# A change to a kernel

A Trainium2 kernel in raw Bass for eight cores. Each change is traced through the code before it is run; then its result is given, and at the end why.

## The inputs

From the reference program:

~~~python
kernel_name = 'mk_seq_postln_d1_jaxref_1024_b21275'
def setup_inputs(seed: int = 0):
    np.random.seed(seed)
    _w = jnp.asarray
    def _L0_attn_setup():
        import jax, jax.numpy as jnp
        import numpy as np
        B, S, D, K = (4, 4096, 1024, 64)
        key = jax.random.key(seed)
        kx, kq, kk, kv, ko = jax.random.split(key, 5)
        scale = 1.0 / np.sqrt(D)
        return {'x': jax.random.normal(kx, (B, S, D), dtype=jnp.float32), 'Wq': jax.random.uniform(kq, (K, D), dtype=jnp.float32, minval=-scale, maxval=scale), 'Wk': jax.random.uniform(kk, (K, D), dtype=jnp.float32, minval=-scale, maxval=scale), 'Wv': jax.random.uniform(kv, (K, D), dtype=jnp.float32, minval=-scale, maxval=scale), 'Wo': jax.random.uniform(ko, (D, K), dtype=jnp.float32, minval=-1.0 / np.sqrt(K), maxval=1.0 / np.sqrt(K))}
    _L0_attn_in = _L0_attn_setup()
    def _L0_ffn_setup():
        import jax, jax.numpy as jnp
        import numpy as np
        B, S, H, E, K, F = (4, 2048, 1024, 8, 512, 4096)
        key = jax.random.key(seed)
        k0, k1, k2, k3 = jax.random.split(key, 4)
        sc = lambda d: 1.0 / np.sqrt(d).astype(np.float32)
        return {'x': jax.random.normal(k0, (B, S, H), jnp.float32), 'Wg': jax.random.normal(k1, (E, H), jnp.float32) * sc(H), 'W1': jax.random.normal(k2, (E, H, F), jnp.float32) * sc(H), 'b1': jnp.zeros((E, F), jnp.float32), 'W2': jax.random.normal(k3, (E, F, H), jnp.float32) * sc(F), 'b2': jnp.zeros((E, H), jnp.float32)}
    _L0_ffn_in = _L0_ffn_setup()
    _d = {
        "L0_attn_x": _L0_attn_in["x"],
        "L0_attn_Wq": _L0_attn_in["Wq"],
        "L0_attn_Wk": _L0_attn_in["Wk"],
        "L0_attn_Wv": _L0_attn_in["Wv"],
        "L0_attn_Wo": _L0_attn_in["Wo"],
        "L0_ffn_Wg": _L0_ffn_in["Wg"],
        "L0_ffn_W1": _L0_ffn_in["W1"],
        "L0_ffn_b1": _L0_ffn_in["b1"],
        "L0_ffn_W2": _L0_ffn_in["W2"],
        "L0_ffn_b2": _L0_ffn_in["b2"],
    }
    _x0 = _d["L0_attn_x"]
    _d["L0_attn_x"] = jax.random.normal(jax.random.fold_in(jax.random.key(seed), 1), (8, 2048, 1024), dtype=_x0.dtype)
    del _x0
    return _d
~~~

## The kernel

This version passes the check below. Parts that the changes do not touch are left out, as marked.

~~~python
import numpy as np
import ml_dtypes
import concourse.bass as bass
import concourse.mybir as mybir
from concourse.bass_utils import run_bass_kernel_spmd
from contextlib import ExitStack
F32 = mybir.dt.float32
BF16 = mybir.dt.bfloat16
I32 = mybir.dt.int32
AF = mybir.ActivationFunctionType
ALU = mybir.AluOpType
IOA = bass.IndirectOffsetOnAxis
AX = mybir.AxisListType.X
S = 2048
D = 1024
HT = 8
E = 8
F = 4096
FT = 32
QD = 64
KSEL = 512
NCH = S // 128
NG = 4
NS = KSEL // 128
EPS = 1e-5
# ... lines 26 to 31 left out
AM_OFF = [0, 512, 896, 1152]
# ... lines 33 to 42 left out
def build_program():
    nc = bass.Bass("TRN2", target_bir_lowering=False)
    def din(name, shape, dt=F32):
        return nc.dram_tensor(name, shape, dt, kind="ExternalInput").ap()
    x_d = din("x", [S, D])
    xT_d = din("xT", [NG, 128, HT * 512])
    wkvq_d = din("wkvq", [128, HT * 192])
    woN_d = din("woN", [128, HT * QD])
    woT_d = din("woT", [QD, D])
    wg_d = din("wg", [128, HT * 32])
    w1_d = din("w1", [E, 8, 128, 4096])
    w2_d = din("w2", [E, 2, 4, 128, 4096])
# ... lines 55 to 61 stand in the diff
    x1bf = nc.dram_tensor("x1bf", [S, D], BF16, kind="Internal").ap()
    with ExitStack() as st_:
        def sb(name, shape, dt=F32):
            return st_.enter_context(nc.sbuf_tensor(name, shape, dt))
        def sem(name):
            return st_.enter_context(nc.semaphore(name))
        big0 = sb("big0", [128, FT * 512], BF16)
        ring = sb("ring", [128, RING, 4096], BF16)
        exT2 = [sb(f"exT{i}", [128, HT * KSEL], BF16) for i in range(2)]
# ... lines 71 to 75 left out
        slot = [ring[:, i, :].rearrange("p (j f) -> p j f", j=HT) for i in range(RING)]
        xTf = [big0[:, 8192 * i:8192 * (i + 1)].bitcast(F32).rearrange(
            "p (k t) -> p k t", k=HT) for i in range(2)]
        xTb = [exT2[i][:].rearrange("p (k t) -> p k t", k=HT) for i in range(2)]
        def two_slots(i):
            return ring[:, i:i + 2, :].rearrange("p s f -> p (s f)").bitcast(F32)
        xn = [outsb[:]] + [two_slots(i).rearrange("p (c d) -> p c d", d=D)
# ... lines 83 to 85 left out
        xsel = [t.bitcast(F32).rearrange("p (c d) -> p c d", d=D)
                for t in (exg[:].rearrange("p s d -> p (s d)"), exT2[0][:])]
        pre_f = two_slots(6)
# ... lines 89 to 95 stand in the diff
        Qb = [pre_b[0:QD, 2048 + 512 * i:2560 + 512 * i] for i in range(2)]
        woT_b = pre_b[0:QD, 3072:4096]
        pick_f = pick_a[:].rearrange("p c t -> p (c t)").bitcast(F32)
        exp_k = pick_f[0:QD, 0:512]
        exp_q = pick_f[0:QD, 512:1024]
        pre_g = two_slots(4)
        num_f = pre_g[0:QD + 1, 0:512]
        wg_f = pre_g[:, 512:768].rearrange("p (k e) -> p k e", k=HT)
        wg_c = pre_g[:, 768:1024].rearrange("p (k e) -> p k e", k=HT)
        mean_w = pre_g[:, 1024:1152]
        pre_h = pre_g[:, 1152:2560].bitcast(BF16)
        amb = pre_h[:, 0:1280]
        num_b = pre_h[0:QD, 1280:1792]
        kvt = pre_h[:, 1792:2312].rearrange("p (c m) -> p c m", c=4)
        sq_scr = sb("sq_scr", [128, D], BF16)
        state_f = sb("state_f", [QD, QD + 1])
        kv_b = sb("kv_b", [QD, QD + 1], BF16)
        wg_s = sb("wg_s", [128, 32])
        wg_m = sb("wg_m", [128, 32])
        gw_e = sb("gw_e", [QD + 1, 9])
# ... lines 116 to 119 left out
        rden = sb("rden", [128, NCH])
# ... lines 121 to 127 left out
        sums = sb("sums", [128, NCH, 2])
        ssq = sb("ssq", [128, NCH])
        mean1 = sb("mean1", [128, NCH])
        msq1 = sb("msq1", [128, NCH])
        var1 = sb("var1", [128, NCH])
        ln1 = sb("ln1", [128, NCH])
        rstd1 = sb("rstd1", [128, NCH])
# ... lines 135 to 141 left out
        ge = sq_scr[:, 0:896].rearrange("p (k t) -> p k t", k=7)
# ... lines 143 to 155 left out
        gsum = sb("gsum", [128, NS])
        G2 = [sb(f"G{i}", [128, NS]) for i in range(2)]
        idx2 = [sb(f"idx{i}", [128, NS], I32) for i in range(2)]
# ... lines 159 to 165 stand in the diff
        same = cb[:, 640:768]
# ... lines 167 to 176 stand in the diff
        rstd2 = sb("rstd2", [128, NCH])
        shift2 = sb("shift2", [128, NCH])
        fin = e_sb[:].rearrange("p c e -> p (c e)")
        fin_st = fin[:, 0:48].rearrange("p (s v) -> p s v", s=NS)
        fin_mv = fin[:, 48:56].rearrange("p (s v) -> p s v", s=NS)
        fin_ln = fin[:, 56:60]
        fin_rstd = fin[:, 60:64]
        fin_shift = fin[:, 64:68]
# ... lines 185 to 200 stand in the diff
        s_woTb = sem("s_woTb")
        s_wgs = sem("s_wgs")
        s_wgm = sem("s_wgm")
        s_wgc = sem("s_wgc")
# ... lines 205 to 210 stand in the diff
        s_exp = sem("s_exp")
        s_vb = sem("s_vb")
        s_part = sem("s_part")
        s_feat = sem("s_feat")
        s_kvt = sem("s_kvt")
        s_kvts = sem("s_kvts")
        s_am = sem("s_am")
        s_amb = sem("s_amb")
# ... lines 219 to 222 left out
        s_kvs = sem("s_kvs")
        s_gd = sem("s_gd")
        s_lgx = sem("s_lgx")
        s_del = sem("s_del")
        s_x1p = sem("s_x1p")
        s_sq = sem("s_sq")
        s_var = sem("s_var")
        s_ln = sem("s_ln")
        s_rstd = sem("s_rstd")
# ... lines 232 to 274 left out
        def _(sync):
            def load_xT(g):
                if g >= 2:
                    sync.wait_ge(s_gx, g - 1)
                sync.dma_start(out=xTf[g % 2].rearrange("p k t -> p (k t)"),
                               in_=xT_d[g]).then_inc(s_xT[g], 16)
            def load_xn(g):
                sync.dma_start(
# ... lines 283 to 291 stand in the diff
            load_xT(3)
            load_xn(2)
            load_xn(3)
            for g in range(NG):
                sync.wait_ge(s_norm, 4 * (g + 1))
                sync.dma_start(
                    out=x1acc[512 * g:512 * (g + 1), :].rearrange("(c p) d -> p c d", p=128),
                    in_=xn[g]).then_inc(s_x1st, 16)
# ... lines 300 to 311 left out
        def _(gpsimd):
            def wload(gi):
                e, k = divmod(gi, NPC)
                if gi >= RING:
                    gpsimd.wait_ge(s_tffn, piece_done(gi - RING))
                src = w1_d[e, k] if k < 8 else w2_d[e, (k - 8) // 4, (k - 8) % 4]
                gpsimd.dma_start(out=ring[:, gi % RING, :],
                                 in_=src).then_inc(s_wld[gi % RING], 16)
# ... lines 320 to 333 left out
            def scatter_adds(e):
# ... lines 335 to 337 left out
                for sN in range(NS):
                    gpsimd.indirect_dma_start(
                        x1acc, IOA(idx2[e % 2][:, sN:sN + 1], 0),
                        outsb[:, sN, :], None,
                        compute_op=ALU.add,
                    ).then_inc(s_gsc, 16)
            gpsimd.wait_ge(s_woT, 16)
# ... lines 345 to 351 stand in the diff
                                         rstd1[:, c:c + 1], nmr1[:, c:c + 1],
                                         ALU.mult, ALU.add).then_inc(s_norm, 1)
                gpsimd.wait_ge(s_norm, 4 * (g + 1))
# ... lines 355 to 365 stand in the diff
            wload(7)
            gpsimd.wait_ge(s_x1st, 16 * NG)
            for gi in range(8, RING):
                wload(gi)
            for gi in range(RING, E * NPC):
                e, k = divmod(gi - RING, NPC)
                wload(gi)
# ... lines 373 to 390 left out
                    out_d, IOA(idx2[(E - 1) % 2][:, sN:sN + 1], 0),
                    outsb[:, sN, :], None,
                ).then_inc(s_fout, 16)
# ... lines 394 to 470 stand in the diff
                                       amb[:, AM_OFF[j]:AM_OFF[j] + n],
# ... lines 472 to 500 stand in the diff
            for r in range(ROUNDS):
                tensor.wait_ge(s_cnt, r + 1)
                tensor.matmul(bank[3][:, 0:8], same, cnt[:],
# ... lines 504 to 509 left out
            tensor.transpose(bank[2][:, 0:128], slot_t, identf).then_inc(s_slotT, 1)
            def t_dispatch(e):
                tensor.wait_ge(s_pick, e + 1)
                for c in range(NCH):
                    mm = tensor.matmul(ps_gd, pick_a[:, c, :],
                                       pay[:, c, :, :].rearrange("p s v -> p (s v)"),
                                       start=(c == 0), stop=(c == NCH - 1))
                mm.then_inc(s_disp, 1)
            def t_exT(e, sN):
# ... lines 519 to 525 left out
                mm.then_inc(s_ext, 1)
# ... lines 527 to 529 left out
            for e in range(E):
# ... lines 531 to 533 left out
                for g8 in range(8):
# ... lines 535 to 538 left out
                    for jj in range(4):
# ... lines 540 to 549 left out
                        mm.then_inc(s_tffn, 1)
# ... lines 551 to 553 left out
                for hh in range(2):
                    for q in range(4):
# ... lines 556 to 559 left out
                        for i in range(NS):
# ... lines 561 to 565 left out
                            for f in range(8):
                                mm = tensor.matmul(PS4[sN][:],
# ... lines 568 to 570 left out
                            if q == 3:
                                mm = tensor.matmul(PS4[sN][:], ones_b[:],
                                                   b2bf2[e % 2][0:1, 512 * hh:512 * (hh + 1)],
                                                   start=False, stop=True)
                                mm.then_inc(s_tffn, 1)
                        if q < 3:
                            mm.then_inc(s_tffn, 1)
# ... lines 578 to 580 left out
        def _(vector):
            vcnt = [0]
            def vg(ins):
# ... lines 584 to 598 stand in the diff
                vector.scalar_tensor_tensor(Qb[g % 2], exp_q, 1.0, bank[1][0:QD, :],
                                            ALU.min, ALU.max).then_inc(s_feat, 1)
            def stats_a(g):
                cs = slice(4 * g, 4 * g + 4)
                vg(vector.tensor_tensor(mean1[:, cs], sums[:, cs, 0], sums[:, cs, 1], ALU.add))
                vg(vector.tensor_scalar_mul(mean1[:, cs], mean1[:, cs], 1.0 / D))
                vg(vector.tensor_tensor(msq1[:, cs], mean1[:, cs], mean1[:, cs], ALU.mult))
                vector.wait_ge(s_sq, 4 * g + 4)
                vector.scalar_tensor_tensor(var1[:, cs], ssq[:, cs], 1.0 / D, msq1[:, cs],
                                            ALU.mult, ALU.subtract).then_inc(s_var, 1)
            def stats_b(g):
                cs = slice(4 * g, 4 * g + 4)
                vector.wait_ge(s_rstd, g + 1)
                vector.scalar_tensor_tensor(nmr1[:, cs], mean1[:, cs], -1.0, rstd1[:, cs],
                                            ALU.mult, ALU.mult).then_inc(s_nmr, 1)
                vg(vector.tensor_tensor(
                    lg[:, cs, :], lgx[:, cs, :],
                    rstd1[:, cs].unsqueeze(2).broadcast_to((128, 4, E)), ALU.mult))
                vg(vector.reduce_max(lmax[:, cs].unsqueeze(2), lg[:, cs, :], AX))
                vector.tensor_tensor(
                    lg[:, cs, :], lg[:, cs, :],
                    lmax[:, cs].unsqueeze(2).broadcast_to((128, 4, E)),
                    ALU.subtract).then_inc(s_lgm, 1)
            def stats_c(g):
                cs = slice(4 * g, 4 * g + 4)
                vector.wait_ge(s_esm, g + 1)
                vg(vector.reduce_sum(esum[:, cs].unsqueeze(2), e_sb[:, cs, :], AX))
                vg(vector.reciprocal(erec[:, cs], esum[:, cs]))
                vector.tensor_tensor(
                    sm_sb[:, cs, :], e_sb[:, cs, :],
                    erec[:, cs].unsqueeze(2).broadcast_to((128, 4, E)),
                    ALU.mult).then_inc(s_sm, 1)
            vector.memset(one_row[:], 1.0)
            vector.memset(ones_b[:], 1.0)
            vector.memset(kbias[:, 0:QD], 1.0)
            vector.memset(kbias[:, QD:128], 0.0)
            vector.memset(kvt[:, :, 128:129], 1.0)
            vector.memset(mean_w, 1.0 / D)
            vg(vector.memset(gw_e[:], 0.0))
            vector.memset(gw_e[QD:QD + 1, 8:9], 1.0)
# ... lines 639 to 679 stand in the diff
                vg(vector.tensor_tensor(
                    gdr[:, cs, :], gd_ps[:, :, 0:E],
# ... lines 682 to 711 stand in the diff
                vg(vector.tensor_tensor(cand[:], thr[:].bitcast(I32).broadcast_to((128, 8)),
                                        step_s[:, r, :], ALU.bitwise_or))
                with nc.allow_low_precision(reason="counts up to 128 are exact in bf16"):
                    for k in range(1, 8):
                        ins = vector.tensor_scalar(ge[:, k - 1, :], prob,
                                                   cand[:, k:k + 1].bitcast(F32), None,
                                                   ALU.is_ge, ALU.add,
                                                   accum_out=cnt[:, k:k + 1])
                ins.then_inc(s_cnt, 1)
                vector.wait_ge(s_sum, r + 1)
                vg(vector.scalar_tensor_tensor(kept[:], bank[3][:, 0:8], float(KSEL),
                                               cand[:].bitcast(F32),
                                               ALU.is_ge, ALU.mult))
                vg(vector.reduce_max(thr[:], kept[:], AX))
            with nc.allow_low_precision(reason="counts up to 128 are exact in bf16"):
                vector.tensor_scalar(gt, prob, thr[:], None, ALU.is_gt, ALU.add,
                                     accum_out=tot[:, 0:1])
                vector.tensor_scalar(eq, prob, thr[:], None, ALU.is_equal, ALU.add,
                                     accum_out=tot[:, 1:2]).then_inc(s_tot, 1)
# ... lines 731 to 742 left out
            vector.scalar_tensor_tensor(slot_t, gt, 4096.0, eq,
                                        ALU.add, ALU.add).then_inc(s_slot, 1)
# ... lines 745 to 755 left out
            def picks(e):
# ... lines 757 to 773 left out
                vector.tensor_tensor(
# ... lines 775 to 777 left out
                    ALU.mult).then_inc(s_pick, 1)
            def slots_of(e):
# ... lines 780 to 783 left out
                vector.scalar_tensor_tensor(idx2[e % 2][:], dg[:, :, 1], 128.0,
                                            dg[:, :, 0], ALU.mult,
                                            ALU.add).then_inc(s_idx, 1)
# ... lines 787 to 790 left out
            for e in range(E - 1):
                picks(e + 1)
                slots_of(e + 1)
                for hh in range(2):
                    for i in range(NS):
# ... lines 796 to 799 left out
                        vector.tensor_scalar(outsb[:, sN, 512 * hh:512 * (hh + 1)],
                                             PS4[sN][:], G2[e % 2][:, sN:sN + 1],
                                             None, ALU.mult).then_inc(s_vffn, 1)
# ... lines 803 to 807 left out
            def shift_of(c):
                vector.wait_ge(s_rstd2, c + 1)
                vector.scalar_tensor_tensor(shift2[:, c:c + 1], mv[:, c, 0:1], -1.0,
                                            rstd2[:, c:c + 1], ALU.mult,
                                            ALU.mult).then_inc(s_shift2, 1)
            def last_half(hh, i):
# ... lines 814 to 817 left out
                vector.scalar_tensor_tensor(outsb[:, sN, hs], PS4[sN][:],
                                            G2[e % 2][:, sN:sN + 1],
                                            xsel[sN // 2][:, sN % 2, hs],
                                            ALU.mult, ALU.add).then_inc(s_vffn, 1)
# ... lines 822 to 840 left out
            for i in range(NS):
# ... lines 842 to 845 left out
                vector.scalar_tensor_tensor(fin_shift[:, sN:sN + 1], fin_mv[:, sN, 0:1], -1.0,
                                            fin_rstd[:, sN:sN + 1], ALU.mult,
# ... lines 848 to 874 stand in the diff
            def parts(g):
# ... lines 876 to 918 stand in the diff
                    scalar.wait_ge(s_ext, NS * e + sN + 1)
                    scalar.activation(
                        exT2[e % 2][:].rearrange("p (k s) -> p k s", k=HT)[
                            :, :, 128 * sN:128 * (sN + 1)],
# ... lines 923 to 929 stand in the diff
                    scalar.activation(h1T(kk), bank[kk % 2][:], AF.Gelu_apprx_tanh,
                                      bias=b1f[:, e, kk:kk + 1]).then_inc(s_affn, 1)
                if e + 1 < E:
                    a_exT(e + 1)
            def rstd_of(c):
                scalar.wait_ge(s_var2, c + 1)
                scalar.activation(lnv[:, c:c + 1], mv[:, c, 1:2], AF.Ln,
                                  bias=C_EPS).then_inc(s_ln2, 1)
                scalar.wait_ge(s_ln2, c + 1)
                scalar.activation(rstd2[:, c:c + 1], lnv[:, c:c + 1], AF.Exp,
                                  scale=-0.5).then_inc(s_rstd2, 1)
            rstd_of(0)
            for c in range(NCH):
# ... lines 943 to 945 left out
                scalar.activation(x2[:, c, :], x2[:, c, :], AF.Identity,
                                  bias=shift2[:, c:c + 1],
                                  scale=rstd2[:, c:c + 1]).then_inc(s_norm2, 1)
            def fin_rstd_of(i):
                sN = S_ORDER[1][i]
                scalar.wait_ge(s_fvar, i + 1)
                scalar.activation(fin_ln[:, sN:sN + 1], fin_mv[:, sN, 1:2], AF.Ln,
                                  bias=C_EPS).then_inc(s_fln, 1)
                scalar.wait_ge(s_fln, i + 1)
                scalar.activation(fin_rstd[:, sN:sN + 1], fin_ln[:, sN:sN + 1], AF.Exp,
                                  scale=-0.5).then_inc(s_frstd, 1)
            for i in range(NS):
# ... lines 958 to 960 left out
                scalar.activation(outsb[:, sN, :], outsb[:, sN, :], AF.Identity,
                                  bias=fin_shift[:, sN:sN + 1],
                                  scale=fin_rstd[:, sN:sN + 1]).then_inc(s_fnorm, 1)
    return nc
def _consts():
    i = np.arange(128)
    bf = ml_dtypes.bfloat16
    triu = (i[:, None] <= i[None, :]).astype(np.float32)
    cmask = np.concatenate([triu, np.ones((128, 384), np.float32)], axis=1)
    same = i[:, None] % E == i[None, :] % E
    before = same & (i[:, None] // E < i[None, :] // E)
    t = i[:, None] + 128 * np.arange(NCH)[None, :]
# ... lines 973 to 981 stand in the diff
def _rows_by_tile(w):
    n, m = w.shape
    return np.ascontiguousarray(
        w.reshape(n // 128, 128, m).transpose(1, 0, 2)).reshape(128, -1)
def _w1_tiles(w1):
    w = np.asarray(w1).reshape(E, 8, 128, 8, 512)
    return np.ascontiguousarray(w.transpose(0, 3, 2, 1, 4)).reshape(E, 8, 128, 4096)
def _w2_tiles(w2):
    w = np.asarray(w2).reshape(E, 4, 8, 128, 2, 512)
    return np.ascontiguousarray(w.transpose(0, 4, 1, 3, 2, 5)).reshape(E, 2, 4, 128, 4096)
def kernel(L0_attn_x, L0_attn_Wq, L0_attn_Wk, L0_attn_Wv, L0_attn_Wo,
           L0_ffn_Wg, L0_ffn_W1, L0_ffn_b1, L0_ffn_W2, L0_ffn_b2):
    x = np.asarray(L0_attn_x)
    B = x.shape[0]
    nc = build_program()
    wk, wv, wq = (np.asarray(w) for w in (L0_attn_Wk, L0_attn_Wv, L0_attn_Wq))
    wo = np.ascontiguousarray(L0_attn_Wo)
    wg = np.zeros((D, 32), np.float32)
# ... lines 1000 to 1018 left out
~~~

## The check

Each version is built for the chip and then run in the instruction-level simulator with its race detector on. The run must end, and the outputs must be finite and agree with the reference within bounds. A version can fail by a data race, a semaphore race, a deadlock, NaN or inf, wrong values, a read of memory that it has not written, or a refusal by the build. The simulator fills memory that was never written with NaN and refuses most reads of bytes that still belong to an earlier tile. The race detector takes semaphore waits and drains, with what follows from them, as order. Queue order serves between TensorE's matmuls and transposes, except in the row-tile case below; on another engine it does not order a compute instruction's write after an earlier compute instruction's read, whatever the distance. It also counts as data races, when nothing orders them, two engines on one PSUM bank and 32-partition quadrant, reads included; two matmuls from different row tiles of one tiling mode into one bank and quadrant; and two Pool instructions in which different Q7 cores both read or both write the same 16 partitions, the cores being counted from each operand's start partition. A wait on an engine's compute instruction covers its earlier compute instructions. Most reads of SBUF or PSUM bytes last written under another tensor's name are refused, padding included.

## Change 1, to the kernel above

~~~diff
--- before.py
+++ after.py
@@ -55,7 +55,7 @@
     b1_d = din("b1", [128, E * FT])
     b2_d = din("b2", [E, D])
     cb_d = din("cb", [128, 1060], BF16)
-    cf_d = din("cf", [128, 138])
+    cf_d = din("cf", [128, 128])
     step_d = din("step", [128, ROUNDS * 8], I32)
     out_d = nc.dram_tensor("out", [S, D], F32, kind="ExternalOutput").ap()
     x1acc = nc.dram_tensor("x1acc", [S, D], F32, kind="Internal").ap()
@@ -89,7 +89,7 @@
         wkvq_f = pre_f[:, 0:1536]
         woT_f = pre_f[0:QD, 1536:2560]
         woN_f = pre_f[:, 2560:3072].rearrange("p (k m) -> p k m", k=HT)
-        part = [pre_f[:, 3072 + 512 * i:3584 + 512 * i] for i in range(2)]
+        part = [pre_f[:, 3072 + 128 * i:3200 + 128 * i] for i in range(2)]
         pre_b = exg[:].rearrange("p s d -> p (s d)")
         wkvq_b = pre_b[:, 0:1536].rearrange("p (k m) -> p k m", k=HT)
         KVb = pre_b[:, 1536:2048]
@@ -159,7 +159,8 @@
         b1f = sb("b1f", [128, E, FT])
         b2bf2 = [sb(f"b2bf{i}", [1, D], BF16) for i in range(2)]
         cb = sb("cb_s", [128, 1060], BF16)
-        cf = sb("cf_s", [128, 138])
+        cf = sb("cf_s", [128, 128])
+        cns = sb("cns", [128, 2])
         step_s = sb("step_s", [128, ROUNDS, 8], I32)
         identb = cb[:, 0:128]
         cmask = cb[:, 128:640]
@@ -167,10 +168,9 @@
         before = cb[:, 768:896]
         ids_sb = cb[:, 896:928].rearrange("p (c t) -> p c t", t=2)
         iota_s = cb[:, 928:1060]
-        identf = cf[:, 0:128]
-        sel32 = cf[:, 128:136]
-        C_EPS = cf[:, 136:137]
-        C_NEG = cf[0:QD, 137:138]
+        identf = cf[:]
+        C_EPS = cns[:, 0:1]
+        C_NEG = cns[0:QD, 1:2]
         half_st = sb("half_st", [128, NCH, 12])
         mv = sb("mv", [128, NCH, 2])
         lnv = sb("lnv", [128, NCH])
@@ -185,16 +185,26 @@
         bank = [st_.enter_context(nc.psum_tensor(f"bank{i}", [128, 512], F32))
                 for i in range(8)]
         kvt_ps = bank[7][:, 0:256].bitcast(BF16)
-        gd_ps = bank[7][:, 256:292].rearrange("p (c e) -> p c e", e=9)
-        xg_ps = bank[7][:, 320:352].rearrange("p (c e) -> p c e", e=E)
+        am_ps = [bank[3][:, 0:512], bank[4][:, 0:384], bank[2][:, 128:384], bank[4][:, 384:512]]
+        gx_ps = bank[2][:, 0:128]
+        st_ps = bank[7][0:QD, 256:256 + QD + 1]
+        xt_ps = bank[1][:, 0:128]
+        xg_ps = xt_ps.rearrange("p (c m) -> p c m", m=32)[:, :, 0:E]
+        gd_ps = bank[1][:, 128:164].rearrange("p (c e) -> p c e", e=9)
+        gw_ps = bank[6][0:QD, 0:8]
+        wm_ps = bank[6][:, 32:64]
         ps_gd = bank[4][:, 0:5 * NS]
         ps_ex = [bank[5][:].bitcast(BF16), bank[6][:].bitcast(BF16)]
         PS4 = [bank[2], bank[3], bank[0], bank[1]]
         s_wkvq = sem("s_wkvq")
         s_xT = [sem(f"s_xT{g}") for g in range(NG)]
+        s_xTh = sem("s_xTh")
+        s_wg = sem("s_wg")
+        s_woN = sem("s_woN")
+        s_step = sem("s_step")
+        s_b1 = sem("s_b1")
         s_xn = [sem(f"s_xn{g}") for g in range(NG)]
         s_cst = sem("s_cst")
-        s_wsm = sem("s_wsm")
         s_woT = sem("s_woT")
         s_init = sem("s_init")
         s_wb = sem("s_wb")
@@ -205,6 +215,7 @@
         s_gw = sem("s_gw")
         s_gwe = sem("s_gwe")
         s_xTb = sem("s_xTb")
+        s_xTc = sem("s_xTc")
         s_kv = sem("s_kv")
         s_q = sem("s_q")
         s_gx = sem("s_gx")
@@ -283,9 +294,19 @@
                     out=xn[g],
                     in_=x_d[512 * g:512 * (g + 1), :].rearrange("(c p) d -> p c d", p=128),
                 ).then_inc(s_xn[g], 16)
+            sync.dma_start(out=wg_f.rearrange("p k e -> p (k e)"),
+                           in_=wg_d).then_inc(s_wg, 16)
             sync.dma_start(out=wkvq_f, in_=wkvq_d).then_inc(s_wkvq, 16)
-            load_xT(0)
+            for h, s_half in ((0, s_xT[0]), (1, s_xTh)):
+                sync.dma_start(
+                    out=xTf[0][:, 4 * h:4 * h + 4, :].rearrange("p k t -> p (k t)"),
+                    in_=xT_d[0, :, 2048 * h:2048 * (h + 1)]).then_inc(s_half, 16)
+            sync.dma_start(out=cb[:], in_=cb_d).then_inc(s_cst, 16)
+            sync.dma_start(out=woN_f.rearrange("p k m -> p (k m)"),
+                           in_=woN_d).then_inc(s_woN, 16)
             load_xT(1)
+            sync.dma_start(out=woT_f, in_=woT_d).then_inc(s_woT, 16)
+            sync.dma_start(out=cf[:], in_=cf_d).then_inc(s_cst, 16)
             load_xn(0)
             load_xT(2)
             load_xn(1)
@@ -345,7 +366,14 @@
             gpsimd.tensor_copy(woT_b, woT_f).then_inc(s_woTb, 1)
             b2load(0)
             b2load(1)
-            for g in range(NG):
+            def cast_hi(g):
+                gpsimd.wait_ge(s_xT[g], 16)
+                gpsimd.wait_ge(s_xTc, g)
+                if g >= 2:
+                    gpsimd.wait_ge(s_q, g - 1)
+                gpsimd.tensor_copy(xTb[g % 2][:, 4:8, :],
+                                   xTf[g % 2][:, 4:8, :]).then_inc(s_xTc, 1)
+            def norm(g):
                 gpsimd.wait_ge(s_nmr, g + 1)
                 for c in range(4 * g, 4 * g + 4):
                     gpsimd.tensor_scalar(xn[g][:, c % 4, :], xn[g][:, c % 4, :],
@@ -355,11 +383,20 @@
                 gpsimd.dma_start(
                     out=x1bf[512 * g:512 * (g + 1), :].rearrange("(c p) d -> p c d", p=128),
                     in_=xn[g]).then_inc(s_x1b, 16)
-                if g == 1:
-                    gpsimd.wait_ge(s_xn[3], 16)
-                if g >= 1:
-                    wload(2 * g - 2)
-                    wload(2 * g - 1)
+            cast_hi(1)
+            cast_hi(2)
+            norm(0)
+            cast_hi(3)
+            norm(1)
+            gpsimd.wait_ge(s_xn[3], 16)
+            wload(0)
+            wload(1)
+            norm(2)
+            wload(2)
+            wload(3)
+            norm(3)
+            wload(4)
+            wload(5)
             gpsimd.wait_ge(s_x1b, 16 * NG)
             gathers(0)
             wload(6)
@@ -394,77 +431,69 @@
             gpsimd.wait_ge(s_fout, 16 * NS)
         @block.tensor
         def _(tensor):
-            def t_kvq(g):
-                xb = xTb[g % 2]
-                tensor.wait_ge(s_xTb, g + 1)
-                if g > 0:
-                    tensor.wait_ge(s_feat, 2 * g - 1)
-                    tensor.wait_ge(s_vb, g)
+            def mm_kv(g, lo, hi):
+                for kt in range(lo, hi):
+                    mm = tensor.matmul(bank[0][:], wkvq_b[:, kt, 0:128], xTb[g % 2][:, kt, :],
+                                       start=False, stop=(kt == HT - 1))
+                return mm
+            def mm_q(g, lo, hi):
+                for kt in range(lo, hi):
+                    mm = tensor.matmul(bank[1][0:QD, :], wkvq_b[:, kt, 128:192],
+                                       xTb[g % 2][:, kt, :],
+                                       start=False, stop=(kt == HT - 1))
+                return mm
+            def bias_kv():
                 tensor.matmul(bank[0][:], kbias[:], one_row[:], start=True, stop=False)
-                for kt in range(HT):
-                    mm = tensor.matmul(bank[0][:], wkvq_b[:, kt, 0:128], xb[:, kt, :],
-                                       start=False, stop=(kt == HT - 1))
-                mm.then_inc(s_kv, 1)
-                if g > 0:
-                    tensor.wait_ge(s_feat, 2 * g)
+            def bias_q():
                 tensor.matmul(bank[1][0:QD, :], ones_b[0:1, 0:QD], one_row[:],
                               start=True, stop=False)
-                for kt in range(HT):
-                    mm = tensor.matmul(bank[1][0:QD, :], wkvq_b[:, kt, 128:192], xb[:, kt, :],
-                                       start=False, stop=(kt == HT - 1))
-                mm.then_inc(s_q, 1)
+            def t_kv(g):
+                tensor.wait_ge(s_feat, 2 * g - 1)
+                tensor.wait_ge(s_vb, g)
+                if g >= 2:
+                    tensor.wait_ge(s_x1p, 4 * (g - 2) + 1)
+                bias_kv()
+                tensor.wait_ge(s_xTb, g + 1)
+                mm_kv(g, 0, 4)
+                tensor.wait_ge(s_xTc, g + 1)
+                mm_kv(g, 4, HT).then_inc(s_kv, 1)
+            def t_q(g):
+                tensor.wait_ge(s_feat, 2 * g)
+                bias_q()
+                mm_q(g, 0, HT).then_inc(s_q, 1)
             def t_gate(g):
                 if g > 0:
                     tensor.wait_ge(s_part, g)
+                    tensor.wait_ge(s_amb, 4 * g)
                 for kt in range(HT):
-                    r = 32 * (kt % 4)
-                    mm = tensor.matmul(bank[2][r:r + 32, :], wg_c[:, kt, :],
-                                       xTf[g % 2][:, kt, :],
-                                       start=(kt < 4), stop=(kt >= 4))
+                    for c in range(4):
+                        mm = tensor.matmul(gx_ps[32 * c:32 * (c + 1), :], wg_c[:, kt, :],
+                                           xTf[g % 2][:, kt, 128 * c:128 * (c + 1)],
+                                           start=(kt == 0), stop=(kt == HT - 1))
                 mm.then_inc(s_gx, 1)
-            tensor.wait_ge(s_init, 1)
-            tensor.wait_ge(s_wb, 1)
-            t_kvq(0)
-            tensor.wait_ge(s_wgs, 1)
-            tensor.matmul(bank[7][:, 0:32], mean_w, wg_s[:],
-                          start=True, stop=True).then_inc(s_wgm, 1)
-            tensor.wait_ge(s_wgc, 1)
-            for kt in range(HT):
-                mm = tensor.matmul(bank[7][0:QD, 64:72], woN_f[:, kt, :], wg_c[:, kt, 0:E],
-                                   start=(kt == 0), stop=(kt == HT - 1))
-            mm.then_inc(s_gw, 1)
-            t_gate(0)
-            for g in range(NG):
+            def t_am(g):
                 tensor.wait_ge(s_feat, 2 * g + 2)
                 tensor.wait_ge(s_vb, g + 1)
+                tensor.wait_ge(s_part, g + 1)
                 if g > 0:
-                    tensor.wait_ge(s_lgx, g)
-                else:
-                    tensor.wait_ge(s_gwe, 1)
-                    tensor.wait_ge(s_cst, 48)
+                    tensor.wait_ge(s_kvs, g)
                 for c in range(4):
                     mm = tensor.transpose(kvt_ps[:, 128 * c:128 * (c + 1)],
                                           KVb[:, 128 * c:128 * (c + 1)], identb)
                 mm.then_inc(s_kvt, 1)
-                if g > 0:
-                    tensor.wait_ge(s_x1p, 4 * g - 1)
                 for j in range(4):
-                    n = 128 * (4 - j)
-                    if j >= 2:
-                        tensor.wait_ge(s_amb, 4 * g + j - 1)
-                    tensor.matmul(bank[3 + j % 2][:, 0:n], KVb[0:QD, 128 * j:128 * (j + 1)],
-                                  Qb[g % 2][:, 128 * j:512],
-                                  start=True, stop=True).then_inc(s_am, 1)
-                if g + 1 < NG:
-                    t_kvq(g + 1)
-                    t_gate(g + 1)
+                    mm = tensor.matmul(am_ps[j], KVb[0:QD, 128 * j:128 * (j + 1)],
+                                       Qb[g % 2][:, 128 * j:512],
+                                       start=True, stop=True)
+                mm.then_inc(s_am, 1)
+            def t_num(g):
                 if g > 0:
                     tensor.wait_ge(s_x1p, 4 * g)
                     tensor.wait_ge(s_kvs, g)
                     tensor.matmul(bank[5][0:QD + 1, :], kv_b[:], Qb[g % 2],
                                   start=True, stop=False)
                 tensor.wait_ge(s_kvts, g + 1)
-                tensor.wait_ge(s_amb, 4 * g + 4)
+                tensor.wait_ge(s_amb, 4 * (g + 1))
                 for j in range(4):
                     n = 128 * (4 - j)
                     mm = tensor.matmul(bank[5][0:QD + 1, 128 * j:512], kvt[:, j, 64:129],
@@ -472,29 +501,72 @@
                                        start=(g == 0 and j == 0), stop=(j == 3))
                 mm.then_inc(s_num, 1)
                 for c in range(4):
-                    mm = tensor.matmul(bank[7][0:QD, 0:QD + 1], kvt[:, c, 0:QD],
+                    mm = tensor.matmul(st_ps, kvt[:, c, 0:QD],
                                        kvt[:, c, 64:129], start=(c == 0), stop=(c == 3))
                 mm.then_inc(s_st, 1)
-                tensor.wait_ge(s_kvs, g + 1)
+            def t_gd(g):
+                if g + 1 < NG:
+                    tensor.wait_ge(s_feat, 2 * g + 4)
+                tensor.wait_ge(s_part, g + 1)
+                tensor.transpose(xt_ps, part[g % 2], identf)
                 tensor.wait_ge(s_numf, g + 1)
-                tensor.wait_ge(s_part, g + 1)
                 for c in range(4):
-                    tensor.matmul(gd_ps[:, c, :], num_f[:, 128 * c:128 * (c + 1)], gw_e[:],
-                                  start=True, stop=True)
-                    mm = tensor.matmul(xg_ps[:, c, :], part[g % 2][:, 128 * c:128 * (c + 1)],
-                                       sel32, start=True, stop=True)
+                    mm = tensor.matmul(gd_ps[:, c, :], num_f[:, 128 * c:128 * (c + 1)], gw_e[:],
+                                       start=True, stop=True)
                 mm.then_inc(s_gd, 1)
+            def t_delta(g, c, b):
+                tensor.matmul(bank[b][:], num_b[:, 128 * c:128 * (c + 1)],
+                              woT_b[:, 0:512], start=True, stop=True)
+                tensor.matmul(bank[b + 1][:], num_b[:, 128 * c:128 * (c + 1)],
+                              woT_b[:, 512:1024], start=True, stop=True).then_inc(s_del, 1)
+            tensor.wait_ge(s_init, 1)
+            tensor.wait_ge(s_wgs, 1)
+            tensor.matmul(wm_ps, mean_w, wg_s[:], start=True, stop=True).then_inc(s_wgm, 1)
+            tensor.wait_ge(s_wb, 1)
+            bias_kv()
+            bias_q()
+            tensor.wait_ge(s_xTb, 1)
+            mm_kv(0, 0, 4)
+            mm_q(0, 0, 4)
+            tensor.wait_ge(s_xTc, 1)
+            mm_kv(0, 4, HT).then_inc(s_kv, 1)
+            mm_q(0, 4, HT).then_inc(s_q, 1)
+            tensor.wait_ge(s_wgc, 1)
+            t_gate(0)
+            tensor.wait_ge(s_woN, 16)
+            for kt in range(HT):
+                mm = tensor.matmul(gw_ps, woN_f[:, kt, :], wg_c[:, kt, 0:E],
+                                   start=(kt == 0), stop=(kt == HT - 1))
+            mm.then_inc(s_gw, 1)
+            tensor.wait_ge(s_cst, 32)
+            t_am(0)
+            t_kv(1)
+            t_q(1)
+            t_gate(1)
+            tensor.wait_ge(s_gwe, 1)
+            tensor.wait_ge(s_woTb, 1)
+            for g in range(NG):
+                t_num(g)
+                t_gd(g)
+                if g + 1 < NG:
+                    t_am(g + 1)
                 tensor.wait_ge(s_numb, g + 1)
-                if g == 0:
-                    tensor.wait_ge(s_woTb, 1)
-                for c in range(4):
-                    if c >= 2:
-                        tensor.wait_ge(s_x1p, 4 * g + c - 1)
-                    b = 3 if c % 2 == 0 else 5
-                    tensor.matmul(bank[b][:], num_b[:, 128 * c:128 * (c + 1)],
-                                  woT_b[:, 0:512], start=True, stop=True)
-                    tensor.matmul(bank[b + 1][:], num_b[:, 128 * c:128 * (c + 1)],
-                                  woT_b[:, 512:1024], start=True, stop=True).then_inc(s_del, 1)
+                tensor.wait_ge(s_lgx, g + 1)
+                t_delta(g, 0, 0)
+                t_delta(g, 1, 5)
+                if g + 2 < NG:
+                    t_kv(g + 2)
+                    tensor.wait_ge(s_x1p, 4 * g + 2)
+                    t_delta(g, 2, 5)
+                    t_q(g + 2)
+                    tensor.wait_ge(s_x1p, 4 * g + 3)
+                    t_delta(g, 3, 5)
+                    t_gate(g + 2)
+                else:
+                    tensor.wait_ge(s_x1p, 4 * g + 1)
+                    t_delta(g, 2, 0)
+                    tensor.wait_ge(s_x1p, 4 * g + 2)
+                    t_delta(g, 3, 5)
             tensor.wait_ge(s_sm, NG)
             tensor.transpose(bank[2][:, 0:128], sm_sb[:].rearrange("p c e -> p (c e)"),
                              identf).then_inc(s_probT, 1)
@@ -584,15 +656,16 @@
                 ins.then_inc(s_vself, 1)
                 vcnt[0] += 1
                 vector.wait_ge(s_vself, vcnt[0])
-            def cast_xT(g):
+            def cast_lo(g):
                 vector.wait_ge(s_xT[g], 16)
                 if g >= 2:
                     vector.wait_ge(s_q, g - 1)
-                vector.tensor_copy(xTb[g % 2], xTf[g % 2]).then_inc(s_xTb, 1)
+                vector.tensor_copy(xTb[g % 2][:, 0:4, :],
+                                   xTf[g % 2][:, 0:4, :]).then_inc(s_xTb, 1)
             def feats(g):
                 vector.wait_ge(s_exp, 2 * g + 1)
                 if g > 0:
-                    vector.wait_ge(s_am, 4 * g)
+                    vector.wait_ge(s_am, g)
                 vector.scalar_tensor_tensor(KVb[0:QD, :], exp_k, 1.0, bank[0][0:QD, :],
                                             ALU.min, ALU.max).then_inc(s_feat, 1)
                 vector.wait_ge(s_exp, 2 * g + 2)
@@ -639,41 +712,60 @@
             vector.memset(cnt[:, 0:1], float(KSEL // NCH))
             vector.memset(thr[:], 0.0)
             vector.memset(zero[:], 0.0)
+            vector.memset(cns[:, 0:1], EPS)
+            vector.memset(cns[:, 1:2], -1.0)
             vector.memset(state_f[:], 0.0).then_inc(s_init, 1)
-            vector.wait_ge(s_wkvq, 16)
-            vector.tensor_copy(wkvq_b.rearrange("p k m -> p (k m)"), wkvq_f).then_inc(s_wb, 1)
-            cast_xT(0)
-            vector.wait_ge(s_wsm, 48)
+            def masks(g):
+                vector.wait_ge(s_am, g + 1)
+                for j in range(4):
+                    n = 128 * (4 - j)
+                    vector.tensor_tensor(amb[:, AM_OFF[j]:AM_OFF[j] + n],
+                                         am_ps[j], cmask[:, 0:n],
+                                         ALU.mult).then_inc(s_amb, 1)
+            def x_plus_attn(g, c, b):
+                cc = 4 * g + c
+                vector.wait_ge(s_del, cc + 1)
+                vector.scalar_tensor_tensor(
+                    xn[g][:, c, 0:512], bank[b][:], rden[:, cc:cc + 1],
+                    xn[g][:, c, 0:512], ALU.mult, ALU.add,
+                    accum_out=sums[:, cc, 0:1])
+                vector.scalar_tensor_tensor(
+                    xn[g][:, c, 512:1024], bank[b + 1][:], rden[:, cc:cc + 1],
+                    xn[g][:, c, 512:1024], ALU.mult, ALU.add,
+                    accum_out=sums[:, cc, 1:2]).then_inc(s_x1p, 1)
+            vector.wait_ge(s_wg, 16)
             vector.reduce_sum(wg_s[:].unsqueeze(2), wg_f.rearrange("p k e -> p e k"),
                               AX).then_inc(s_wgs, 1)
             vector.wait_ge(s_wgm, 1)
-            vg(vector.tensor_copy(wg_m[:], bank[7][:, 0:32]))
+            vg(vector.tensor_copy(wg_m[:], wm_ps))
             vector.tensor_tensor(wg_c, wg_f,
                                  wg_m[:].unsqueeze(1).broadcast_to((128, HT, 32)),
                                  ALU.subtract).then_inc(s_wgc, 1)
+            vector.wait_ge(s_wkvq, 16)
+            vector.tensor_copy(wkvq_b.rearrange("p k m -> p (k m)"), wkvq_f).then_inc(s_wb, 1)
+            cast_lo(0)
+            vector.wait_ge(s_xTh, 16)
+            vector.tensor_copy(xTb[0][:, 4:8, :], xTf[0][:, 4:8, :]).then_inc(s_xTc, 1)
             feats(0)
             vector.wait_ge(s_gw, 1)
-            vector.tensor_copy(gw_e[0:QD, 0:E], bank[7][0:QD, 64:72]).then_inc(s_gwe, 1)
-            cast_xT(1)
-            vector.wait_ge(s_cst, 48)
+            vector.tensor_copy(gw_e[0:QD, 0:E], gw_ps).then_inc(s_gwe, 1)
+            vector.wait_ge(s_cst, 32)
+            cast_lo(1)
+            masks(0)
             for g in range(NG):
                 cs = slice(4 * g, 4 * g + 4)
-                for j in range(4):
-                    n = 128 * (4 - j)
-                    vector.wait_ge(s_am, 4 * g + j + 1)
-                    vector.tensor_tensor(amb[:, AM_OFF[j]:AM_OFF[j] + n],
-                                         bank[3 + j % 2][:, 0:n], cmask[:, 0:n],
-                                         ALU.mult).then_inc(s_amb, 1)
-                if g > 0:
-                    stats_b(g - 1)
                 if g + 1 < NG:
                     feats(g + 1)
+                if g > 0:
+                    vector.wait_ge(s_x1p, 4 * g)
+                    stats_a(g - 1)
                 vector.wait_ge(s_numf, g + 1)
                 vector.tensor_copy(num_b, num_f[0:QD, :]).then_inc(s_numb, 1)
                 vector.wait_ge(s_st, g + 1)
-                vg(vector.tensor_tensor(state_f[:], state_f[:], bank[7][0:QD, 0:QD + 1],
-                                        ALU.add))
+                vg(vector.tensor_tensor(state_f[:], state_f[:], st_ps, ALU.add))
                 vector.tensor_copy(kv_b[:], state_f[:]).then_inc(s_kvs, 1)
+                if g > 0:
+                    stats_b(g - 1)
                 vector.wait_ge(s_gd, g + 1)
                 vg(vector.tensor_scalar_add(deneps[:, cs].unsqueeze(2), gd_ps[:, :, 8:9], 1e-6))
                 vg(vector.reciprocal(rden[:, cs], deneps[:, cs]))
@@ -682,30 +774,25 @@
                     rden[:, cs].unsqueeze(2).broadcast_to((128, 4, E)), ALU.mult))
                 vector.tensor_tensor(lgx[:, cs, :], gdr[:, cs, :], xg_ps,
                                      ALU.add).then_inc(s_lgx, 1)
+                if g + 2 < NG:
+                    cast_lo(g + 2)
                 vector.wait_ge(s_xn[g], 16)
-                for c in range(4):
-                    cc = 4 * g + c
-                    b = 3 if c % 2 == 0 else 5
-                    vector.wait_ge(s_del, cc + 1)
-                    vector.scalar_tensor_tensor(
-                        xn[g][:, c, 0:512], bank[b][:], rden[:, cc:cc + 1],
-                        xn[g][:, c, 0:512], ALU.mult, ALU.add,
-                        accum_out=sums[:, cc, 0:1])
-                    vector.scalar_tensor_tensor(
-                        xn[g][:, c, 512:1024], bank[b + 1][:], rden[:, cc:cc + 1],
-                        xn[g][:, c, 512:1024], ALU.mult, ALU.add,
-                        accum_out=sums[:, cc, 1:2]).then_inc(s_x1p, 1)
-                if g + 2 < NG:
-                    cast_xT(g + 2)
+                x_plus_attn(g, 0, 0)
+                x_plus_attn(g, 1, 5)
+                if g + 1 < NG:
+                    masks(g + 1)
+                x_plus_attn(g, 2, 5 if g + 2 < NG else 0)
+                x_plus_attn(g, 3, 5)
                 if g > 0:
                     stats_c(g - 1)
-                vector.wait_ge(s_x1p, 4 * g + 4)
-                stats_a(g)
+            vector.wait_ge(s_x1p, 4 * NG)
+            stats_a(NG - 1)
             stats_b(NG - 1)
             stats_c(NG - 1)
             vector.wait_ge(s_sm, NG)
             vg(vector.tensor_copy(gsplit[:, :, :, 0], sm_sb[:]))
             vg(vector.tensor_tensor(gres, sm_sb[:], gsplit[:, :, :, 0], ALU.subtract))
+            vector.wait_ge(s_step, 16)
             vector.wait_ge(s_probT, 1)
             vg(vector.tensor_copy(prob, bank[2][:, 0:128]))
             for r in range(ROUNDS):
@@ -848,27 +935,21 @@
                                             ALU.mult).then_inc(s_fshift, 1)
         @block.scalar
         def _(scalar):
-            scalar.dma_start(out=wg_f.rearrange("p k e -> p (k e)"),
-                             in_=wg_d).then_inc(s_wsm, 16)
-            scalar.dma_start(out=cf[:], in_=cf_d).then_inc(s_cst, 16)
-            scalar.dma_start(out=woN_f.rearrange("p k m -> p (k m)"),
-                             in_=woN_d).then_inc(s_wsm, 16)
-            scalar.dma_start(out=cb[:], in_=cb_d).then_inc(s_cst, 16)
-            scalar.dma_start(out=woT_f, in_=woT_d).then_inc(s_woT, 16)
             scalar.dma_start(out=step_s[:].rearrange("p r k -> p (r k)"),
-                             in_=step_d).then_inc(s_cst, 16)
+                             in_=step_d).then_inc(s_step, 16)
             scalar.dma_start(out=b1f[:].rearrange("p e f -> p (e f)"),
-                             in_=b1_d).then_inc(s_wsm, 16)
-            def exps(g):
+                             in_=b1_d).then_inc(s_b1, 16)
+            def exp_kv(g):
                 scalar.wait_ge(s_kv, g + 1)
                 if g > 0:
                     scalar.wait_ge(s_feat, 2 * g)
                 scalar.activation(exp_k, bank[0][0:QD, :], AF.Exp,
                                   bias=C_NEG).then_inc(s_exp, 1)
                 if g > 0:
-                    scalar.wait_ge(s_am, 4 * g)
+                    scalar.wait_ge(s_am, g)
                 scalar.activation(KVb[QD:128, :], bank[0][QD:128, :],
                                   AF.Copy).then_inc(s_vb, 1)
+            def exp_of_q(g):
                 scalar.wait_ge(s_q, g + 1)
                 scalar.activation(exp_q, bank[1][0:QD, :], AF.Exp,
                                   bias=C_NEG).then_inc(s_exp, 1)
@@ -876,43 +957,62 @@
                 scalar.wait_ge(s_gx, g + 1)
                 if g >= 2:
                     scalar.wait_ge(s_gd, g - 1)
-                scalar.activation(part[g % 2], bank[2][:], AF.Copy).then_inc(s_part, 1)
+                scalar.activation(part[g % 2], gx_ps, AF.Copy).then_inc(s_part, 1)
+            def squares(g, c):
+                cc = 4 * g + c
+                scalar.wait_ge(s_x1p, cc + 1)
+                if cc > 0:
+                    scalar.wait_ge(s_sq, cc)
+                scalar.activation(sq_scr[:], xn[g][:, c, :], AF.Square,
+                                  accum_out=ssq[:, cc:cc + 1]).then_inc(s_sq, 1)
+            def rstd_of_x1(g):
+                cs = slice(4 * g, 4 * g + 4)
+                scalar.wait_ge(s_var, g + 1)
+                scalar.activation(ln1[:, cs], var1[:, cs], AF.Ln,
+                                  bias=C_EPS).then_inc(s_ln, 1)
+                scalar.wait_ge(s_ln, g + 1)
+                scalar.activation(rstd1[:, cs], ln1[:, cs], AF.Exp,
+                                  scale=-0.5).then_inc(s_rstd, 1)
             def e_soft(g):
                 cs = slice(4 * g, 4 * g + 4)
                 scalar.wait_ge(s_lgm, g + 1)
                 scalar.activation(e_sb[:, cs, :], lg[:, cs, :], AF.Exp).then_inc(s_esm, 1)
-            scalar.wait_ge(s_cst, 48)
-            exps(0)
+            scalar.wait_ge(s_init, 1)
+            exp_kv(0)
+            exp_of_q(0)
             parts(0)
             for g in range(NG):
-                cs = slice(4 * g, 4 * g + 4)
                 scalar.wait_ge(s_kvt, g + 1)
                 if g > 0:
                     scalar.wait_ge(s_st, g)
                 scalar.activation(kvt[:, :, 0:128],
                                   kvt_ps.rearrange("p (c m) -> p c m", c=4),
                                   AF.Copy).then_inc(s_kvts, 1)
-                if g + 1 < NG:
-                    exps(g + 1)
+                if g == 0:
+                    exp_kv(1)
+                    exp_of_q(1)
+                    parts(1)
+                else:
+                    squares(g - 1, 0)
+                    squares(g - 1, 1)
+                    if g + 1 < NG:
+                        exp_kv(g + 1)
+                    squares(g - 1, 2)
+                    if g + 1 < NG:
+                        exp_of_q(g + 1)
+                    squares(g - 1, 3)
+                    if g + 1 < NG:
+                        parts(g + 1)
                 scalar.wait_ge(s_num, g + 1)
                 scalar.activation(num_f, bank[5][0:QD + 1, :], AF.Copy).then_inc(s_numf, 1)
-                if g + 1 < NG:
-                    parts(g + 1)
                 if g > 0:
-                    e_soft(g - 1)
-                for c in range(4):
-                    cc = 4 * g + c
-                    scalar.wait_ge(s_x1p, cc + 1)
-                    if cc > 0:
-                        scalar.wait_ge(s_sq, cc)
-                    scalar.activation(sq_scr[:], xn[g][:, c, :], AF.Square,
-                                      accum_out=ssq[:, cc:cc + 1]).then_inc(s_sq, 1)
-                scalar.wait_ge(s_var, g + 1)
-                scalar.activation(ln1[:, cs], var1[:, cs], AF.Ln,
-                                  bias=C_EPS).then_inc(s_ln, 1)
-                scalar.wait_ge(s_ln, g + 1)
-                scalar.activation(rstd1[:, cs], ln1[:, cs], AF.Exp,
-                                  scale=-0.5).then_inc(s_rstd, 1)
+                    rstd_of_x1(g - 1)
+                if g > 1:
+                    e_soft(g - 2)
+            e_soft(NG - 2)
+            for c in range(4):
+                squares(NG - 1, c)
+            rstd_of_x1(NG - 1)
             e_soft(NG - 1)
             def a_exT(e):
                 for sN in range(NS):
@@ -923,7 +1023,7 @@
                         ps_ex[sN % 2].rearrange("p (k s) -> p k s", k=HT),
                         AF.Copy).then_inc(s_exe, 1)
             a_exT(0)
-            scalar.wait_ge(s_wsm, 48)
+            scalar.wait_ge(s_b1, 16)
             for e in range(E):
                 for kk in range(FT):
                     scalar.wait_ge(s_tffn, e * T_FFN + kk + 1)
@@ -973,9 +1073,7 @@
     ids = np.stack([t % 128, t // 128], axis=-1).reshape(128, NCH * 2)
     iota = np.tile(np.concatenate([i, np.arange(NS)])[None, :], (128, 1))
     cb = np.concatenate([np.eye(128), cmask, same, before, ids, iota], axis=1).astype(bf)
-    sel32 = (i[:, None] % 32 == np.arange(E)[None, :]).astype(np.float32)
-    cf = np.concatenate([np.eye(128), sel32, np.full((128, 1), EPS), np.full((128, 1), -1.0)],
-                        axis=1).astype(np.float32)
+    cf = np.eye(128).astype(np.float32)
     step = np.arange(8)[None, :] << (27 - 3 * np.arange(ROUNDS))[:, None]
     step = np.tile(step.reshape(1, 8 * ROUNDS), (128, 1)).astype(np.int32)
     return dict(cb=cb, cf=cf, step=step)
~~~

### Trace

1. The hunks in diff order.
 - `cf_d`/`cf` shrink to 128 columns; `part` shrinks to two 128-column buffers in `pre_f`; `cns` [128,2] is new.
 - PSUM map: `am_ps` in banks 3, 4, 2; `gx_ps` in bank 2; `st_ps` in bank 7; `xt_ps`, `xg_ps`, `gd_ps` in bank 1; `gw_ps`, `wm_ps` in bank 6.
 - Semaphores: `s_xTh`, `s_wg`, `s_woN`, `s_step`, `s_b1`, `s_xTc` are added; `s_wsm` goes.
 - Sync takes most constant loads, and xT(0) comes in two halves.
 - GpSimd: `cast_hi`, `norm` and the unrolled weight loads.
 - TensorE: split into helpers and reordered; delta banks become 0/1 and 5/6.
 - VectorE: `cast_lo`, `masks`, `x_plus_attn`; `stats_a(g-1)`, `stats_b(g-1)` and `stats_c(g-1)` sit inside trip g.
 - ScalarE: `squares` interleaved, `rstd_of_x1(g-1)`, and `e_soft(g-2)` under `if g > 1`.
 - `_consts`: `cf` is a plain identity.

2. Constants. Does ScalarE read `C_NEG` before it exists? VectorE writes both `cns` columns before `vector.memset(state_f[:], 0.0).then_inc(s_init, 1)`, and ScalarE executes `scalar.wait_ge(s_init, 1)` before `exp_kv(0)`. `s_cst` gets 16 + 16 from `cb` and `cf`, and printed waits ask for 32. `step_s` and `b1f` have waits of their own. These close.

3. xT casts. `s_xTc` has two incrementing engines. VectorE makes value 1; `cast_hi(g)` waits for `s_xTc` >= g before making g+1, so `cast_hi(1)` cannot come before VectorE's increment. `cast_hi(2)` overwrites xTb[0][4:8] after `s_q` >= 1, which covers both first-group readers. `load_xT(2)` waits `s_gx` >= 1, and TensorE had passed `s_xTb` and `s_xTc` before that gate. No semaphore race is found here.

4. Bank 2 holds `gx_ps` and `am_ps[2]`. `t_gate(1)` waits `s_part` 1 and `s_amb` 4, so both readers have finished. `t_am(g)` waits `s_part` g+1 before writing columns 128 to 383. The gate's four column tiles start in separate quadrants, and the Trainium skill's PSUM page puts the zero region at bank times quadrants written, so their start flags do not clear one another. `am_ps[2]`'s start flag comes after the gate group ended.

5. Banks 0, 1, 5, 6 and 7. `t_gd(0)` writes bank 1 after `s_feat` 4. `t_delta(0,0,0)` follows `s_lgx` 1 and `t_am(1)`, which waited `s_feat` 4 and `s_vb` 2, so banks 0 and 1 are drained. `t_kv(2)` waits `s_x1p` 1. At g=2, `t_delta(2,2,0)` waits `s_x1p` 9, and VectorE uses bank 0 there too, since g+2 = 4. Bank 5 is protected by `s_x1p` 4g before `t_num(g)`. In bank 7, `t_am(g+1)` waits `s_kvs` g+1, after VectorE's read of `st_ps`. `gw_ps` is read before `s_gwe`, which TensorE waits for before any delta into bank 6.

6. Gate values. `gx_ps` row 32c+e, column t is transposed into row t, column 32c+e; `xg_ps` selects columns 0 to 7 of each 32. With all eight `kt` accumulated, that is the sum which `sel32` formed. `lgx` adds SBUF `gdr` and PSUM `xg_ps`, only one PSUM input. Values agree.

7. SBUF reuse. `masks(g+1)` overwrites `amb` after `s_am` g+2, which lies after `t_num(g)` on TensorE. `KVb` is rewritten after `s_am` g. `part[g % 2]` is reused after `s_gd` g-1. `num_b` is rewritten after `s_del` 4g+4. All ordered.

8. Does the first trip run? TensorE: `s_wgs`, `wm_ps`, KV(0), Q(0), gate(0), `gw_ps`, `t_am(0)`. VectorE: `feats(0)`, `gw_e`, `cast_lo(1)`, `masks(0)`. Then `t_kv(1)`, `t_q(1)`, `t_gate(1)` with `s_amb` 4. ScalarE at g=0 does kvt, `exp_kv(1)`, `exp_of_q(1)`, `parts(1)`, `num_f`. VectorE trip 0 reaches `x_plus_attn(0,3,5)`: `s_x1p` is 4. No cycle in this trip.

9. Trip 1, VectorE: `feats(2)`, `stats_a(0)` (`s_sq` 4, then `s_var` 1), `num_b`, state, `stats_b(0)` (`s_rstd` 1, then `s_lgm` 1), `lgx`, `cast_lo(3)`, adds for group 1 with `masks(2)` between, and finally `if g > 0: stats_c(g - 1)`, meaning `stats_c(0)`. ScalarE trip 1: kvt(1), squares of group 0, `exp_kv(2)`, `exp_of_q(2)`, `parts(2)`, `num_f`, then `rstd_of_x1(0)`, which needs `s_var` 1 and gets it. `if g > 1: e_soft(g - 2)` is false at g=1, so `s_esm` remains 0 after ScalarE's trip 1.

10. Who then raises `s_esm` to 1? `stats_c(0)` starts with `vector.wait_ge(s_esm, g + 1)`, a wait for 1. The only increment printed is in `e_soft`, and `e_soft(0)` is the last item of ScalarE's trip 2. Can ScalarE reach it while VectorE stands there?
 - kvt(2) needs `s_kvt` 3 and `s_st` 2: TensorE's `t_am(2)` in its trip 1, satisfied.
 - `squares(1, 0..3)` need `s_x1p` up to 8: VectorE did all four adds before `stats_c(0)`.
 - `exp_kv(3)`, `exp_of_q(3)` need `s_kv` 4, `s_q` 4, `s_feat` 6 and `s_am` 3: available; `cast_lo(3)` came earlier on VectorE.
 - `parts(3)` needs `s_gx` 4 and `s_gd` 2: `t_gate(3)` has `s_part` 3 and `s_amb` 12.
 - `num_f` needs `s_num` 3: `t_num(2)` has `s_x1p` 8, `s_kvs` 2, `s_kvts` 3, `s_amb` 12.
 - Next is `rstd_of_x1(g - 1)` = `rstd_of_x1(1)`, whose first line is `scalar.wait_ge(s_var, g + 1)`, so `s_var` >= 2.

11. `s_var` 2 comes only from `stats_a(1)`. VectorE calls it in trip 2 as `stats_a(g - 1)`, after `feats(3)`, hence after `stats_c(0)` at the end of trip 1. So VectorE waits for `s_esm` 1, from an instruction that ScalarE has behind its `s_var` 2 wait; ScalarE waits for `s_var` 2, from an instruction behind VectorE's `s_esm` wait. Each engine runs its own stream in order, with the waits in it; the Trainium skill's architecture overview gives each its own program counter. Could the tail call `e_soft(NG - 2)` help? It comes after the ScalarE loop, and would be `e_soft(2)`.

12. Can another call be mistaken for the missing one? The numbers are loop-local: `rstd_of_x1(1)` is called only at ScalarE g=2, and `stats_a` at VectorE g=1 gives only group 0. `vg` touches only `s_vself`. No timing enters the cycle: it is present on every schedule.

13. Remaining places. TensorE trip 2 passes `t_num(2)`, then stops in `t_gd(2)` on `s_feat` 8, since `feats(3)` lies in VectorE's trip 2. GpSimd performs `norm(0)` and stops in `norm(1)` on `s_nmr` 2. Neither can release the pair. The weight loads' slots partly rest on left-out lines for `xn`; those loads lie after the stall.

14. Weighing: no race, bad operand or unwritten read was found on the path to the stall, and the PSUM reuse checked is ordered. The VectorE and ScalarE cycle over `s_esm` 1 and `s_var` 2 is certain. Forecast: the run stops in the second group's statistics with VectorE and ScalarE waiting on each other.

Verdict before the run: it deadlocks (chance of passing: 3 in 100).

### Result

The version deadlocked.

~~~text
DeadlockException: Deadlock detected!
simulate(): machine quiescent with 5 timeline(s) still parked — deadlock:
  Core 0: ACT waits for DVE, DVE waits for ACT.
  Core 0: ACT is stuck at I-7065 (EventSemaphore, just before kernel.py:971): s_var (Sem147) is 1 and must be >= 2. DVE I-6288 (TensorScalarPtr, kernel.py:680) would add 1, but comes 19 instructions after I-6269, where DVE is stuck; 2 more instructions would add to it.
  Core 0: DVE is stuck at I-6269 (EventSemaphore, just before kernel.py:698): s_esm (Sem152) is 0 and must be >= 1. ACT I-7070 (Activation, kernel.py:979) would add 1, but comes 5 instructions after I-7065, where ACT is stuck; 3 more instructions would add to it.
  Core 0: SP is stuck at I-65 (EventSemaphore, just before kernel.py:318): s_norm (Sem154) is 4 and must be >= 8. PL I-154 (TensorScalarPtr, kernel.py:379) would add 1, but comes 1 instruction after I-153, where PL is stuck; 11 more instructions would add to it.
  Core 0: PE is stuck at I-958 (EventSemaphore, just before kernel.py:511): s_feat (Sem132) is 6 and must be >= 8. DVE I-6277 (TensorScalarPtr, kernel.py:669) would add 1, but comes 8 instructions after I-6269, where DVE is stuck; 1 more instruction would add to it.
  Core 0: PL is stuck at I-153 (EventSemaphore, just before kernel.py:379): s_nmr (Sem150) is 1 and must be >= 2. DVE I-6296 (TensorScalarPtr, kernel.py:685) would add 1, but comes 27 instructions after I-6269, where DVE is stuck; 2 more instructions would add to it.
~~~

## Trying a fix

Steps 9 to 11 found this cycle: DVE's stuck s_esm (0, needs 1) is `stats_c(0)`, and ACT's s_var (1, needs 2) is `rstd_of_x1(1)`. ScalarE defers `e_soft` by two groups, but VectorE's consumer lags only one. Matching its lag keeps the intended deferral.

~~~diff
--- before.py
+++ after.py
@@ -784,6 +784,7 @@
                 x_plus_attn(g, 2, 5 if g + 2 < NG else 0)
                 x_plus_attn(g, 3, 5)
-                if g > 0:
-                    stats_c(g - 1)
+                if g > 1:
+                    stats_c(g - 2)
+            stats_c(NG - 2)
             vector.wait_ge(s_x1p, 4 * NG)
             stats_a(NG - 1)
~~~

In trips 2 and 3 VectorE passes `stats_a(g - 1)` and `stats_b(g - 1)` before it waits for `e_soft(g - 2)`, so `s_var` and `s_lgm` are supplied first. The tail call meets `e_soft(NG - 2)`, which precedes the last squares. All four groups still raise `s_sm`. The softmax columns are disjoint by group. The remaining risk is a fault in the later weight loads or left-out lines that the early stop hid. Chance of passing: 88 in 100.

The patched version passed the check.

The run confirms that the cycle is gone and that no race, wrong value or second stall was hidden behind it; the patched version was not run on a chip. The patch cures the fault and keeps ScalarE's deferral, giving up only that VectorE's `stats_c` for groups 0 and 1 comes later. By the code, though not run, another place to mend is ScalarE: `e_soft(g - 1)` after `rstd_of_x1(g - 1)`, without the tail `e_soft(NG - 2)`, which would give up that deferral.

## Why change 1 failed

The deciding rule is that each engine runs its waits in the order of its own stream, which step 11 takes from the Trainium skill's architecture overview. An increment that stands behind a blocked wait cannot help.

Before the change both engines kept a lag of one group. ScalarE's trip g ran `e_soft(g - 1)` ahead of its wait for `s_var` g+1, and VectorE's `stats_c(g - 1)` came just before `stats_a(g)`. The change moved the `s_var` wait ahead of an exponent now two groups behind, and left the consumer at one.

A chip would hang too (not run), since the Trainium skill's hang page lists unsatisfiable semaphore waits as a cause of hangs.

The trace in hindsight. The forecast was right. Steps 9 to 11 decided it, and they hold. Step 13's stalls of TensorE and GpSimd agree with the message.

Step 13's remark on weight-load slots leaned on left-out lines for `xn`, and it did not affect the forecast. The patched version leaves the bank, cast and `part` orderings untouched, so its pass agrees with the findings in steps 3 to 7 as far as the check goes.

To carry over. When a software-pipelined stage on one engine is moved to a later trip, recount the lag of the stage that waits for it on the other engine, and write both streams out trip by trip to see whether each engine's wait stands ahead of the increment that the other engine's wait needs. The cycle needs both; one alone only orders the engines.
